# A change to a kernel

A Trainium2 kernel in raw Bass. Each change is traced through the code before it is run; then its result is given, and at the end why.

## The inputs

From the reference program:

~~~python
kernel_name = 'mk_gnn_preln_d4_gnn_r8_c96fd2'
~~~

The reference program's inputs, by name, type and shape:

~~~text
x: float32 [12500, 96]
src: int32 [200000]
dst: int32 [200000]
edge_attr_96: float32 [200000, 96]
L0_gnn_W0: float32 [2, 96, 96]
L0_gnn_b0: float32 [2, 96]
L0_gnn_W1: float32 [2, 96, 96]
L0_gnn_b1: float32 [2, 96]
L0_gnn_W2: float32 [2, 192, 96]
L0_gnn_b2: float32 [2, 96]
L1_gnn_W: float32 [96, 96]
L1_gnn_b: float32 [96]
L2_gnn_W1: float32 [96, 96]
L2_gnn_b1: float32 [96]
L2_gnn_W2: float32 [96, 96]
L2_gnn_b2: float32 [96]
L2_gnn_W3: float32 [96, 96]
L2_gnn_b3: float32 [96]
L3_gnn_Wm1: float32 [192, 96]
L3_gnn_bm1: float32 [96]
L3_gnn_Wm2: float32 [96, 96]
L3_gnn_bm2: float32 [96]
L3_gnn_Wu1: float32 [192, 96]
L3_gnn_bu1: float32 [96]
L3_gnn_Wu2: float32 [96, 96]
L3_gnn_bu2: float32 [96]
~~~

## The kernel

This version passes the check below. Parts that the changes do not touch are left out, as marked.

~~~python
from contextlib import ExitStack
import concourse.bass as bass
from concourse import mybir
F32 = mybir.dt.float32
I32 = mybir.dt.int32
I16 = mybir.dt.int16
F16 = mybir.dt.float16
BF16 = mybir.dt.bfloat16
FP8 = mybir.dt.float8e4
U8 = mybir.dt.uint8
ALU = mybir.AluOpType
ACT = mybir.ActivationFunctionType
AX = mybir.AxisListType.X
N, D = 12500, 96
E = 200000
NT = 98
NPAD = NT * 128
P = 128
TPG = 8
GE = P * TPG
GROUPS = -(-E // GE)
LAST = E - GE
MASKED = (GROUPS * GE - E) // TPG
TAIL = (GROUPS - 1) * GE
TAIL_TILES, TAIL_ROWS = -(-(E - TAIL) // P), (E - TAIL) % P
SHORT = 16 * (TPG - TAIL_TILES)
TAIL_WHOLE = TAIL + (E - TAIL) // P * P
WIN = 128
# ... lines 29 to 35 stand in the diff
TURNS, SLOTS, SIDE = 11, 8, 5
AC = 7
ACW = NT // AC * WIN
LOADS = ((0, 4), (4, 3))
LOADED = [m for m, n in LOADS]
FAR = -1.0e6
# ... lines 42 to 45 left out
WINDOWS = DB * WPB
# ... lines 47 to 58 left out
SETUP_FD = 8
SETUP_ROWS = SETUP_FD + 7
SETUP_T = SETUP_ROWS + 2 + BATCHES + 2
SETUP_EXTRA = SETUP_T + 3 + 18 + 4
SETUP_ROWI = SETUP_EXTRA + 2 + 6
SETUP_TURNED = SETUP_ROWI + 1
# ... lines 65 to 75 stand in the diff
TURN_BATCH_AT = {32 * c - 20 + (FIRST_GROUP_QUAD - 32 * c + 22) % 5 + 5 * n: (c, n) for c in range(1, BATCHES) for n in range(2)}
LEAD = 5
PW, PQ = 3 * D + 2, 3 * D
TURN_AT = 3
HALVES, UNITS = 2, 2 * TURNS
UNIT_AT = 4
# ... lines 82 to 88 stand in the diff
       "clr": (0, 1, 1, 0, 0, 0, 1), "xc": (1, 1, 2, 1, 0, 0, 1), "sq": (1, 1, 2, 1, 0, 0, 1),
       "var": (1, 1, 2, 1, 0, 0, 1), "sd": (1, 1, 2, 1, 0, 0, 1), "read": (0, 1, 1, 1, 1, 1, 1),
       "chain": (3, 3, 7, 5, 1, 1, 6), "h": (1,) * 7, "hi": (1,) * 6 + (0,), "r1": (1,) * 6 + (0,),
       "mid": (1,) * 6 + (0,), "lo": (1,) * 6 + (0,), "tab": (1,) * 7, "par": (0, 1, 1, 1, 1, 1, 0),
       "tr": (0, 0, 0, 1, 1, 1, 1), "ev": (0, 0, 0, 1, 1, 1, 1), "pq": (0,) * 6 + (1,), "pqc": (0,) * 6 + (1,),
       "xl": (0, 0, 1, 1, 0, 0, 1), "res": (0, 0, 1, 1, 0, 0, 1), "ht": (0,) * 6 + (1,), "q": (0,) * 6 + (1,)}
def build(nc, t, out):
    ctx = ExitStack()
    with ctx:
# ... lines 98 to 109 left out
        newparts = [nc.dram_tensor(f"newparts{k}", (P, NT * PQ), BF16, kind="Internal").ap() for k in range(2)]
        part_rows = [parts.rearrange("p (j q) -> (p j) q", q=PQ) for parts in newparts]
        t2 = nc.dram_tensor("t2", (T2_ROWS, 2 * P), I32, kind="Internal").ap()
        dpad = nc.dram_tensor("dpad", (1, 3 * P), I32, kind="Internal").ap()
        amat = nc.dram_tensor("amat", (DB * P * NT * WIN, 1), U8, kind="Internal").ap()
        amat_rows = amat.rearrange("(r n) a -> r (n a)", n=NT * WIN)
        AGG = sb("AGG", [D + 1, N + WIN])
        PARTS = sb("PARTS", [P, NT * PW], BF16)
        SRC = sb("SRC", [P, (GROUPS + 1) * TPG], I32)
        REL = sb("REL", [P, (GROUPS + 1) * TPG])
        GF = sb("GF", [P, PLACE * TPG * (D + 1)])
        G = GF[:, :].rearrange("p (k i f) -> p k i f", k=PLACE, i=TPG)
# ... lines 122 to 134 left out
        GP = [place.bitcast(BF16).rearrange("p (i q) -> p i q", i=TPG) for place in (
# ... lines 136 to 139 left out
        AB = [work[:, 2048 + k * ACW // 4:2048 + (k + 1) * ACW // 4].bitcast(U8) for k in range(AC)]
        AB_BYTES = work[:, 2048:2048 + AC * ACW // 4].bitcast(U8)
        DSB = [work[:, 11400 + k * (D + 1):11400 + (k + 1) * (D + 1)] for k in range(3)]
        BLK = [work[:, k:k + (NT + 1) * WIN // 4].bitcast(FP8) for k in (2048, 8232)]
        OH = [work[:, k * TPG * WIN:(k + 1) * TPG * WIN].rearrange("p (i w) -> p i w", i=TPG) for k in range(2)]
        OHB = [work[:, k * TPG * WIN // 2:(k + 1) * TPG * WIN // 2].bitcast(BF16).rearrange("p (i w) -> p i w", i=TPG)
# ... lines 146 to 166 left out
        ident = sb("ident", [P, P])
# ... lines 168 to 190 left out
        RB = sb("RB", [P, 2 * P], I32)
        LOWS = work[:, 5216:5216 + P].bitcast(I32)
# ... lines 193 to 205 left out
        FREE = [KEYC, ADDR, MULT]
# ... lines 207 to 209 left out
        WSB = [FREE[1][:, 3 * P + (3 + k) * D:3 * P + (4 + k) * D] for k in range(2)]
# ... lines 211 to 224 left out
        PS = ctx.enter_context(nc.psum_tensor("PS", [P, 8, 512], F32))
# ... lines 226 to 235 left out
        S = {name: sem(f"n_{name}") for name in PER}
        R = {name: sem(f"r_{name}") for name in PER if PER[name][1]}
# ... lines 238 to 243 left out
        p_ld = [sem(f"p_ld{m}") for m in range(AC)]
# ... lines 245 to 262 left out
        e_rows = [sem(f"e_rows{k}") for k in range(PLACE)]
        f_oh, f_sum, f_acc = (sem(n) for n in ("f_oh", "f_sum", "f_acc"))
        f_cp, f_turn = sem("f_cp"), sem("f_turn")
        s_src = sem("s_src")
        f_rows = [sem(f"f_rows{k}") for k in range(PLACE)]
# ... lines 268 to 275 left out
        d_turn = sem("d_turn")
        d_add = sem("d_add")
        x_rows = [sem("x_rows0"), sem("x_rows1")]
        x_idx, x_sub, x_oh, x_sum, x_acc = (
            sem(n) for n in ("x_idx", "x_sub", "x_oh", "x_sum", "x_acc"))
        x_ld, x_turn, x_oht, x_pre, x_rel, x_out, x_msg = (
            sem(n) for n in ("x_ld", "x_turn", "x_oht", "x_pre", "x_rel", "x_out", "x_msg"))
        TURN_B, PRE_B, OUT_B = (4, 3), ((5, 6), (2, 3)), (1, 7)
# ... lines 284 to 294 stand in the diff
        NONE = "the tables are built on the chip from destinations in range"
        def at(s, name, phase):
            return 0 if s is R else UNITS * sum(PER[name][:phase])
        def prev(s, name, phase, v):
            return v * PER[name][phase] + (at(s, name, phase) + 1)
        def this(s, name, phase, v, n=0):
            return v * PER[name][phase] + (at(s, name, phase) + n + 2)
        def done(s, name, phase):
            return at(s, name, phase) + UNITS * PER[name][phase] + 1
# ... lines 304 to 307 left out
        def tiles(half, u):
            if half == 0:
                return u * 5, 5, u * 2
            return u * 4 + SPLIT, 3 if isinstance(u, int) and u == TURNS - 1 else 4, u * 2 + 1
        def block_nodes(d):
            return (d + SPLIT if d < HEAD else d - HEAD) * WIN
# ... lines 314 to 322 stand in the diff
            return 4 if not isinstance(f, int) or f < FOURS else NT % 4
        def u3(ap, n):
            return ap[:, 0:n * D].rearrange("p (j f) -> p j f", f=D)
        def apart(phase, half, u):
            return phase > 0 and half == 1 and isinstance(u, int) and u == TURNS - 1
        def beside_last(half, u):
            return half == 1 and isinstance(u, int) and u == TURNS - 2
        def stat(s, name, phase, half, u, part):
            if isinstance(u, int) and u == TURNS - 1 and PER[name][phase] == 2:
# ... lines 332 to 343 left out
        def prod_of(bank, n):
            return PS[:, bank, 0:n * D].rearrange("p (j f) -> p j f", f=D)
        def turned_at(banks_of, j):
            return PS[0:D, banks_of[1], j * P:(j + 1) * P] if j < 4 else PS[0:D, banks_of[0], 0:P]
        def parts_of(phase, half, u):
            t0, n, _ = tiles(half, u)
            rows = (PARTS[:, bass.ds(t0 * PW, n * PW)].rearrange("p (j q) -> p j q", q=PW) if phase == 0 else
                    buffers(phase, half, u)[4][:, 0:n * PQ].rearrange("p (j q) -> p j q", q=PQ))
# ... lines 352 to 360 left out
        def _(sp):
# ... lines 362 to 366 left out
            first = (GROUPS - 1) * GE
# ... lines 368 to 403 left out
            for name, dst in (("dst", REL[:, :].bitcast(I32)), ("src", SRC[:, :])):
# ... lines 405 to 416 left out
                sp.dma_start(tail[:, TAIL_TILES:TPG],
                             t[name][0:P * (TPG - TAIL_TILES)].rearrange("(p i) -> p i", p=P)).then_inc(s_edges, 16)
            def load_pieces(d, b0, m, n):
                sp.wait_ge(d_mm, d * AC + (b0 * AC + m + n))
# ... lines 421 to 430 left out
            def new_parts(a):
                with sp.If(fast > 0):
                    for k in range(2):
                        sp.wait_ge(a_st[k], 16 * ((DB + 1 - k) // 2))
                    sp.wait_ge(S["par"], prev16(S, "par", a, UNITS - 3))
                    for m in range(AC):
                        sp.wait_ge(d_mm, a * DB * AC + m + 1)
# ... lines 438 to 461 left out
            with sp.If(fast > 0):
                sp.wait_ge(f_acc, 2 + GG)
                sp.wait_ge(d_add, 1 + DB)
# ... lines 465 to 468 left out
            sp.dma_start(degs, AGG[D:D + 1, 0:NPAD]).then_inc(s_deg, 16)
# ... lines 470 to 483 left out
            def table_window(g, k, reused=True):
# ... lines 485 to 487 left out
                sp.dma_start(QW[:, k, :], qtable[bass.ds(base, WIN), :]).then_inc(e_q[k], 16)
            def edge_loads(g, row, k):
                sp.wait_ge(e_sum, g + 1)
                if isinstance(g, int) and g == GROUPS - 1:
                    whole, rest = t["edge_attr_96"][TAIL:TAIL_WHOLE, :], t["edge_attr_96"][TAIL_WHOLE:E, :]
                    sp.dma_start(ATTR[k % 2][:, 0:(TAIL_TILES - 1) * D].rearrange("p (i f) -> p i f", f=D),
                                 whole.rearrange("(i p) f -> p i f", p=P)).then_inc(e_attr[k % 2], 16)
# ... lines 495 to 509 left out
            def turned_rows(f):
                n = fours(f)
                sp.dma_start(HT[:, 0:n * P], hturned[:, bass.ds(f * (4 * P), n * P)]).then_inc(z_ht, 16)
                sp.dma_start(XF[:, 0:n * D], xres[:, bass.ds(f * (4 * D), n * D)]).then_inc(z_xl, 16)
# ... lines 514 to 552 left out
            with sp.Else():
                edge_network(False)
                with sp.If(n_extra > 0):
                    sp.wait_ge(e_acc, 2 + GROUPS)
                    with sp.Fori(0, EXTRA) as j:
# ... lines 558 to 561 left out
                        sp.dma_start(QW[:, 0, :], qtable[bass.ds(base, WIN), :]).then_inc(x_ld, 16)
# ... lines 563 to 572 left out
        def _(pool):
# ... lines 574 to 577 left out
            pool.memset(ident[:, :], 0.0).then_inc(s_const, 1)
# ... lines 579 to 599 left out
            def gather(a, k, i, landed):
                pool.indirect_dma_start(G[:, k, i, 0:D], None, table_rows[a % 2],
                                        bass.IndirectOffsetOnAxis(ap=IDX[:, k, i:i + 1], axis=0)).then_inc(landed, 16)
# ... lines 603 to 611 left out
            def gather_tile(a, k, tile, i, landed):
                pool.indirect_dma_start(G[:, k, i, 0:D], None, table_rows[a % 2],
                                        bass.IndirectOffsetOnAxis(ap=SRC[:, tile:tile + 1], axis=0)).then_inc(landed, 16)
            def rows_of(a, g, i):
                if i == 0 and a * GG + g > 1:
                    pool.wait_ge(f_sum, a * GG + g - 1)
                if a == 0:
                    gather_tile(a, place_of(g), (DG + g) * TPG + i, i, f_rows[place_of(g)])
                else:
                    tile = (DG + g) * TPG + i
                    pool.indirect_dma_start(GP[place_of(g)][:, i, :], None, part_rows[a % 2],
                                            bass.IndirectOffsetOnAxis(ap=SRC[:, tile:tile + 1], axis=0)
                                            ).then_inc(f_rows[place_of(g)], 16)
            def tiles_of(g, groups):
# ... lines 626 to 641 left out
            def aggregation(a):
# ... lines 643 to 645 left out
                with pool.If(fast > 0):
                    if a == 1:
                        for k in range(2):
                            pool.wait_ge(a_st[k], 16 * ((DB + 1 - k) // 2))
# ... lines 650 to 658 left out
            def edge_network():
                pool.wait_ge(S["tab"], 16 * done(S, "tab", 6))
                pool.nop(nofuse=True)
                for g in range(GROUPS):
                    if g >= PLACE:
                        pool.wait_ge(e_pre, 2 * (g - PLACE + 1))
# ... lines 665 to 676 left out
        def _(act):
# ... lines 678 to 696 left out
            act.sem_inc(S["ev"], 1)
# ... lines 698 to 703 left out
            def copy_turned_parts(s, phase, half, u):
                t0, n, v = tiles(half, u)
                hts, at_banks = buffers(phase, half, u)[3], banks(phase, half, u)
# ... lines 707 to 712 left out
                last.then_inc(s["hts"], 1)
# ... lines 714 to 738 left out
            def store_rows(s, phase, half, u):
# ... lines 740 to 745 left out
                act.dma_start(tables[phase % 2][:, bass.ds(t0 * D, n * D)], h[:, 0:n * D]).then_inc(s["tab"], 16)
                if PHASES[phase] == "l2c":
                    act.dma_start(rows_dram(qtable, t0, n), u3(qb, n)).then_inc(s["q"], 16)
                if PHASES[phase] in ("l0b", "l1", "l2c"):
                    act.dma_start(xres[:, bass.ds(t0 * D, n * D)], xl[:, 0:n * D]).then_inc(s["res"], 16)
# ... lines 751 to 771 left out
            def evict(phase, half, u):
                t0, n, v = tiles(half, u)
                hts, at_banks = buffers(phase, half, u)[3], banks(phase, half, u)
# ... lines 775 to 787 left out
                last.then_inc(S["ev"], 1)
                if PHASES[phase] == "l2c":
                    act.wait_ge(S["ev"], this(S, "ev", phase, v))
                    act.dma_start(hturned[:, bass.ds(t0 * P, n * P)], hts[0:D, 0:n * P]).then_inc(S["ht"], 16)
            def load_x(phase, half, u, first=False):
# ... lines 793 to 799 left out
                if PHASES[phase] != "l0b":
                    act.dma_start(xl[:, 0:n * D], xres[:, bass.ds(t0 * D, n * D)]).then_inc(loaded, 16)
# ... lines 802 to 817 left out
            def step(s, phase, q, half, u):
                name = PHASES[phase]
                if name in ("l0a", "l0b") and q == 0:
                    copy_turned_parts(s, phase, half, u)
                if q == 0:
                    stage(s, phase, half, u)
                    clear(s, phase, half, u)
                if name in ("l0a", "l0b", "l1", "l2c") and q == 1:
                    square(s, phase, half, u)
                    root(s, phase, half, u)
                if name == "l0b" and q == 2:
                    square(s, phase, half, u, 1)
                    root(s, phase, half, u, 1)
                if name != "l2c" and q == (2 if name == "l0b" else 1):
                    store_rows(s, phase, half, u)
                    first_part(s, phase, half, u)
                if name != "l2c" and q == (3 if name == "l0b" else 2):
                    second_part(s, phase, half, u)
                if name in ("l1", "l2a", "l2b") and q == 2 or name == "l2c" and q == 1:
                    evict(phase, half, u)
                if name != "l2c" and q == (2 if name == "l0a" else 3):
                    store_parts(s, phase, half, u)
                if name == "l2c" and q == 3:
                    store_rows(s, phase, half, u)
                if q == 3:
                    next_x(phase, half, u)
# ... lines 844 to 898 left out
            def place_quad(q):
# ... lines 900 to 904 left out
                if q % QUADS == 0 and b >= 2:
                    act.wait_ge(d_mm, AC * b)
                    act.wait_ge(a_st[b % 2], 16 * (b // 2))
                    act.wait_ge(b_chk, 2 * b - 3)
                blocks = BLK[(b + 1) % 2].rearrange("p (j k) -> p j k", k=WIN)
                for w in range(4 * q, 4 * q + 4):
                    at_col = w % WPB * WN
                    act.wait_ge(b_mm, w + 1)
                    act.activation(blocks[:, :, at_col:at_col + WN],
                                   PS[:, BUILD_B[w % 3], 0:MW + WN].rearrange("p (j k) -> p j k", k=WN), ACT.Copy,
                                   saturate=False).then_inc(b_ev, 1)
            def first_pass():
                at_r = {0: (0, stage_clear), 1: (0, copy_turned_parts), 4: (0, square), 6: (0, root),
                        8: (0, rows_and_first), 10: (0, second_part), 12: (0, store_parts)}
                for q in range(DB * QUADS):
                    place_quad(q + QUADS)
                    i, r = divmod(q - FIRST_QUAD, SIDE * QUADS)
                    if i <= 0:
                        continue
                    for half, r0 in enumerate((6, 22)):
                        if r == r0 and half == 0:
                            act.wait_ge(d_add, 1 + HEAD + SIDE * i)
                        if r == r0 and half == 1:
                            act.wait_ge(f_acc, 2 + SLOTS * i + UNIT_AT - SKIP)
                        if r - r0 in at_r:
                            at_r[r - r0][1](S, 1, half, i - 1)
                act.wait_ge(d_add, 1 + DB)
                act.wait_ge(f_acc, 2 + GG)
# ... lines 933 to 939 left out
                first_part(s, phase, half, u)
            def nodes(s, phase):
                with act.Fori(0, TURNS - 1) as u:
                    for half in range(HALVES):
                        unit(s, phase, half, u)
# ... lines 945 to 967 stand in the diff
            def degrees():
                act.wait_ge(s_dv, DEGREES)
                act.activation(DINV[:, :], DEG[:, :], ACT.Sqrt).then_inc(s_rt, 1)
            def index(g, k, when, used, done, first=0):
                act.wait_ge(used, when)
                act.nop(nofuse=True)
                act.activation(IDX[:, k, :], SRC[:, bass.ds(g * TPG + first * TPG, TPG)], ACT.Copy).then_inc(done, 1)
            def indices(a):
                with act.Fori(0, GROUPS // 2) as i:
# ... lines 977 to 988 left out
            def edge_network(units):
                def group(g, k):
                    act.wait_ge(e_out, g * 2 + 2)
                    if isinstance(g, int) and g == GROUPS - 1:
                        relu(g * 2, k % 2, e_pre, e_rel, 1, TAIL_TILES * P)
# ... lines 994 to 1011 left out
            def extras(a):
                with act.If(n_extra > 0):
# ... lines 1014 to 1017 left out
                    with act.Fori(0, EXTRA) as j:
# ... lines 1019 to 1021 left out
                        act.activation(IDX[:, 0, :], SRC[:, bass.ds(g * TPG, TPG)], ACT.Copy).then_inc(x_idx, 1)
# ... lines 1023 to 1035 left out
            with act.If(fast == 0):
                act.wait_ge(f_sum, 2 + GG)
# ... lines 1038 to 1045 left out
            for a in range(1, 6):
                if a == 1:
                    for k in range(2):
                        act.wait_ge(a_st[k], 16 * ((DB + 1 - k) // 2))
# ... lines 1050 to 1073 left out
        def _(dve):
# ... lines 1075 to 1198 left out
            def edge_lists():
                dve.wait_ge(s_edges, 16 * 12)
                link(dve.tensor_copy(REL[:, :], REL[:, :].bitcast(I32)))
                every = REL[:, 0:GROUPS * TPG].rearrange("p (g i) -> p g i", i=TPG)
# ... lines 1203 to 1209 left out
            def then(s, phase, v, n, ins):
                n[0] += 1
                if phase and isinstance(v, int) and v == UNITS - 1:
                    own, first = (r_last, 0) if s is R else (n_last, sum(PER["chain"][1:phase]))
                    ins.then_inc(own, 1)
                    dve.wait_ge(own, first + n[0])
                    return
                first = 0 if s is R else at(s, "chain", phase) - sum(PER["chain"][1:phase])
                ins.then_inc(s["chain"], 1)
                dve.wait_ge(s["chain"], v * PER["chain"][phase] + (first + n[0]))
            def centred(s, phase, half, u, n, src):
# ... lines 1221 to 1224 left out
                dve.tensor_tensor(xc, src, per_node(mean, size), ALU.add).then_inc(s["xc"], 1)
            def variance(s, phase, half, u, part=0):
# ... lines 1227 to 1229 left out
                dve.reduce_sum(cols[1][:, 0:size], u3(sq, size), AX).then_inc(s["var"], 1)
# ... lines 1231 to 1248 left out
            def begin(s, phase, half, u, n, part=0):
# ... lines 1250 to 1254 left out
                if part == 0:
# ... lines 1256 to 1260 left out
                    dve.tensor_tensor(xc, prod, per_node(scale[:, bass.ds(t0, size)], size), ALU.mult
                                      ).then_inc(s["read"], 1)
                    dve.wait_ge(s["read"], this(s, "read", phase, v))
# ... lines 1264 to 1272 left out
            def finish(s, phase, half, u, n, part=0):
# ... lines 1274 to 1281 left out
                if name == "l0a":
# ... lines 1283 to 1285 left out
                    dve.sem_inc(s["read"], 1)
                    return
                if name == "l0b" and part == 0:
                    dve.tensor_tensor(xc, prod, per_node(inv, size), ALU.mult).then_inc(s["read"], 1)
                    dve.wait_ge(s["read"], this(s, "read", phase, v))
# ... lines 1291 to 1347 left out
            def step(s, phase, q, after, half, u):
                name = PHASES[phase]
                if name == "l0b":
                    if after and q in (1, 2):
                        chain(s, phase, half, u, q - 1)
                elif q == 1 and after == (name != "l2c"):
                    chain(s, phase, half, u)
                if not after:
                    return
                if name == "l2c":
                    if q == 3:
                        halves(half, u)
                    return
                if q == (3 if name == "l0b" else 2):
                    rest(s, phase, half, u)
                if q == (2 if name == "l0a" else 3):
                    third_part(s, phase, half, u)
# ... lines 1365 to 1368 left out
            def nodes(s, phase):
# ... lines 1370 to 1428 left out
            def prepare(c):
                to, low, whole, left = RB[:, 0:P], LOWS, RB[:, P:2 * P], [0]
# ... lines 1431 to 1442 left out
                to, low, whole = (ap.bitcast(F32) for ap in (to, low, whole))
# ... lines 1444 to 1449 left out
                dve.tensor_tensor(low, low, to, ALU.add).then_inc(b_prep, 1)
# ... lines 1451 to 1454 left out
            def make_quad(q):
# ... lines 1456 to 1464 left out
                slots = SLOT16[c % 2][:, 4 * q % P:4 * q % P + 4]
# ... lines 1466 to 1472 left out
            def accumulate(rows, base, sums):
                window = AGG[0:rows, bass.ds(base, WIN)]
                return dve.tensor_tensor(window, window, sums, ALU.add)
            def messages(k, v, outs, done, first=0):
                for b in range(2):
                    dve.wait_ge(outs, v + (b + 1 + first))
# ... lines 1479 to 1482 left out
            def ready(a):
                if a in (1, 2, 6):
                    dve.wait_ge(S["clr"], done(S, "clr", a))
                elif a:
                    dve.wait_ge(S["ev"], done(S, "ev", a))
            def make(g, k, when, used, done, first=0, places=PLACES, tiles_of=OH):
                dve.wait_ge(used, when)
                one_hot(tiles_of[k], REL[:, bass.ds(g * TPG + first * TPG, TPG)], places).then_inc(done, 1)
            def add(g, k, v, sums, accs, rows, net=False, first=0, dense=None):
                base = load(dve, ET.DVE, BASE_I[0:1, bass.ds(g + first, 1)], N - 1)
                dve.wait_ge(sums, v + 3)
                dve.wait_ge(accs, v + 2)
                if dense is not None:
                    dve.wait_ge(d_add, dense)
                accumulate(rows, base, EWIN if net else PS[0:rows, k, 0:WIN]).then_inc(accs, 1)
            def extras(a, rows, net=False):
                with dve.If(n_extra > 0):
                    with dve.Fori(0, EXTRA) as j:
                        v = j + (a * EXTRA + 1)
                        g = load(dve, ET.DVE, XI[0:1, bass.ds(j, 1)], GROUPS)
                        base = load(dve, ET.DVE, XI[0:1, bass.ds(j + P, 1)], N - 1)
                        dve.wait_ge(x_acc, v)
                        dve.tensor_scalar(XREL[:, :], REL[:, bass.ds(g * TPG, TPG)], SHIFT[:, bass.ds(j, 1)], None,
# ... lines 1506 to 1508 left out
                        if net:
                            dve.wait_ge(x_ld, j * 32 + 32)
                            messages(0, j * 2, x_out, x_msg)
                        dve.wait_ge(x_sum, v)
                        accumulate(rows, base, EWIN if net else PS[0:rows, 0, 0:WIN]).then_inc(x_acc, 1)
# ... lines 1514 to 1578 stand in the diff
                rows, added = D + 1, {"blocks": 0, "groups": 0}
                chains = {}
                def sum_parts(d):
                    tile = DSB[d % 3]
                    dve.wait_ge(d_mm, (d + 2) * AC)
                    dve.tensor_reduce(tile[:, 0:D], PS[:, 2 + d % 2, 0:3 * D].rearrange("p (m f) -> p f m", m=3), AX,
                                      ALU.add)
                    dve.tensor_copy(tile[:, D:D + 1], PS[:, 2 + d % 2, 3 * D:3 * D + 1]).then_inc(d_cp, 1)
                def add_block(d):
                    block_cols = AGG[0:rows, block_nodes(d):block_nodes(d) + WIN]
                    dve.wait_ge(d_turn, d + 1)
                    dve.wait_ge(f_acc, added["groups"] + 2)
                    dve.wait_ge(d_add, d + 1)
                    dve.tensor_tensor(block_cols, block_cols, PS[0:rows, 2 + d % 2, 3 * P:4 * P], ALU.add
                                      ).then_inc(d_add, 1)
                    added["blocks"] += 1
                def add_group(g):
                    add(g, 0, g, f_sum, f_acc, rows, first=DG, dense=added["blocks"] + 1)
                    added["groups"] += 1
                def make_group(g):
                    if g < GG:
                        make(g, g % 2, g + 1, f_sum, f_oh, first=DG, places=IOF[:, 0:WIN])
                def counts(b):
# ... lines 1602 to 1605 left out
                    dve.reduce_max(CM[:, b:b + 1], COUNT, AX).then_inc(b_chk, 1)
# ... lines 1607 to 1649 left out
            def can_be_fast():
                dve.wait_ge(b_chk, 2 * DB)
# ... lines 1652 to 1662 left out
            def degrees():
                dve.wait_ge(s_deg, 32)
                steps[0] = COUNTED + 5
                link(dve.tensor_scalar(RDEG[:, :], DEG[:, :], 1.0, None, ALU.max))
                link(dve.reciprocal(RDEG[:, :], RDEG[:, :]))
                link(dve.tensor_scalar(DEG[:, :], DEG[:, :], 1.0, None, ALU.add))
                assert steps[0] == DEGREES
                dve.wait_ge(s_rt, 1)
                link(dve.reciprocal(DINV[:, :], DINV[:, :]))
            def all_groups(a, rows):
                g0 = a * GROUPS
# ... lines 1674 to 1744 left out
            def last_rows(f):
# ... lines 1746 to 1749 left out
                dve.tensor_tensor(u3(HF, n), u3(XF, n), PS[:, 4, 0:n * D].rearrange("p (j f) -> p j f", f=D),
                                  ALU.add).then_inc(z_h, 1)
# ... lines 1752 to 1755 left out
            with dve.If(fast == 0):
                dve.wait_ge(f_sum, 2 + GG)
# ... lines 1758 to 1760 left out
                dve.memset(AGG[:, :], 0.0).then_inc(a_clear, 1)
# ... lines 1762 to 1781 left out
        def _(pe):
# ... lines 1783 to 1810 left out
            def unsplit(s, phase, half, u):
                t0, n, v = tiles(half, u)
                width = PW if phase == 1 else PQ
                pe.wait_ge(s["hts"], before(s, "hts", phase, half, u))
                pe.wait_ge(s["read"], before(s, "read", phase, half, u))
# ... lines 1816 to 1821 left out
            def product(s, phase, half, u):
                name = PHASES[phase]
                t0, n, v = tiles(half, u)
                hts, ags = (buffers(phase, half, u)[k] for k in (3, 7))
                sums = lambda j, rows: ags[0:rows, j * P:(j + 1) * P]
                if name in ("l0a", "l0b"):
                    pe.wait_ge(s["hts"], this(s, "hts", phase, v))
                else:
                    pe.wait_ge(s["read"], before(s, "read", phase, half, u))
                    pe.wait_ge(S["ev"], before(S, "ev", phase, half, u))
# ... lines 1832 to 1845 left out
            def turned(phase, half, u):
# ... lines 1847 to 1849 left out
                pe.wait_ge(S["read"], this(S, "read", phase, v))
# ... lines 1851 to 1853 left out
            def halves(half, u):
                t0, n, v = tiles(half, u)
                hts = buffers(6, half, u)[3]
                pe.wait_ge(S["ev"], this(S, "ev", 6, v))
# ... lines 1858 to 1875 left out
            def step(s, phase, q, after, half, u):
                name = PHASES[phase]
                if q == 0 and not after and name in ("l0a", "l0b"):
                    unsplit(s, phase, half, u)
                if q == 0 and after:
                    product(s, phase, half, u)
                if after and (q == 2 and name in ("l1", "l2a", "l2b") or q == 1 and name == "l2c"):
                    turned(phase, half, u)
                if after and q == 2 and name == "l2c":
                    halves(half, u)
# ... lines 1886 to 1889 left out
            def nodes(s, phase):
# ... lines 1891 to 1905 left out
            def first_layer(k, q, done, tiles_in=TPG):
                for b in range(-(-tiles_in // 4)):
                    bank, n = PRE_B[k][b], min(tiles_in - 4 * b, 4)
                    pe.matmul(PS[0:D, bank, 0:n * P], QW[:, q, :], OHT[k][:, b * HE:b * HE + n * P], start=True, stop=False)
                    for i in range(n):
                        last = pe.matmul(PS[0:D, bank, i * P:(i + 1) * P], G[:, q, 4 * b + i, 0:D], ident[:, :],
                                         start=False, stop=(i == n - 1))
                    last.then_inc(done, 1)
            def edge_out(v, rel, done, tiles_in=TPG):
                for b in range(-(-tiles_in // 4)):
                    pe.wait_ge(rel, v + (b + 1))
                    for i in range(4 * b, min(4 * b + 4, tiles_in)):
# ... lines 1918 to 1920 left out
            def message_sums(k, v, msg, done, tiles_in=TPG):
                for i in range(tiles_in):
                    if i % 4 == 0:
                        pe.wait_ge(msg, v + (i // 4 + 1))
                    last = pe.matmul(EWIN, MSG[:, i, :], OH[k][:, i, :], start=(i == 0), stop=(i == tiles_in - 1))
                last.then_inc(done, 1)
            def group(k, v, landed, rows_sem, oh, sums, accs, rows):
                pe.wait_ge(oh, v + 1)
                pe.wait_ge(rows_sem, landed)
                pe.wait_ge(accs, v + 1)
                window_sums(k, rows, sums)
            def all_groups(a, rows):
                with pe.Fori(0, GROUPS // 2) as i:
# ... lines 1934 to 1936 left out
                with pe.If(n_extra > 0):
                    pe.wait_ge(a_acc, 2 + (a + 1) * GROUPS)
                    with pe.Fori(0, EXTRA) as j:
                        pe.wait_ge(x_oh, j + (a * EXTRA + 1))
                        pe.wait_ge(x_rows[a // 4], j * (16 * TPG) + (a % 4 * EXTRA + 1) * 16 * TPG)
                        window_sums(0, rows, x_sum)
# ... lines 1943 to 2016 stand in the diff
                def build_window(w):
                    if w % 4 == 0:
                        pe.wait_ge(b_oh, w // 4 + 1)
                    if w >= 3:
                        pe.wait_ge(b_ev, w - 2)
# ... lines 2022 to 2024 left out
                def turn_batch(c, n, groups=0):
# ... lines 2026 to 2028 left out
                    pe.wait_ge(f_acc, groups + 2)
                    turned["batches"] += 1
                    values = LOWS if n == 0 else RB[:, P:2 * P]
                    pe.transpose(TURNED_B, values.bitcast(F32), ident[:, :]).then_inc(b_tr, 1)
                def gathered(g):
                    pe.wait_ge(f_oh, g + 1)
                    pe.wait_ge(f_rows[place_of(g)], landed(g) - (SHORT if g == GG - 1 else 0))
                    pe.wait_ge(f_acc, g + 2)
                    pe.wait_ge(b_bt, turned["batches"])
                    n = TPG if g < GG - 1 else TAIL_TILES
                    for i in range(n):
                        last = pe.matmul(PS[0:D + 1, 0, 0:WIN], G[:, place_of(g), i, 0:D + 1], OH[g % 2][:, i, :],
                                         start=(i == 0), stop=(i == n - 1))
                    last.then_inc(f_sum, 1)
                def turn_sums(d):
                    pe.wait_ge(d_cp, d + 1)
                    pe.transpose(PS[0:D + 1, 2 + d % 2, 3 * P:4 * P], DSB[d % 3], ident[:, :]).then_inc(d_turn, 1)
                def beside(q):
                    d, k = divmod(q, QUADS)
                    if k == 3 and d:
                        turn_sums(d - 1)
                    at_group, late = divmod(q - FIRST_GROUP_QUAD, 5)
# ... lines 2051 to 2066 left out
                for d in range(DB):
                    pe.wait_ge(b_ev, WPB * (d + 1))
                    if d >= 2:
                        pe.wait_ge(d_add, d)
# ... lines 2071 to 2083 left out
                pe.transpose(PS[0:1, 7, 0:P], col[:, 5:6], ident[:, :]).then_inc(s_pe, 1)
                turn_sums(DB - 1)
                pe.wait_ge(d_add, 1 + DB)
                pe.wait_ge(s_ones, 1)
                last_units(S, 1)
            def edge_network(units):
                def hidden_layer(g, k, quad):
                    pe.wait_ge(e_oht, g + 1)
                    pe.wait_ge(e_q[k % 4], quad * 16 + (k // 4 + 1) * 16)
                    short = SHORT if isinstance(g, int) and g == GROUPS - 1 else 0
                    pe.wait_ge(e_rows[k % 4], quad * (16 * TPG) + ((k // 4 + 1) * 16 * TPG - short))
                    first_layer(k % 2, k % 4, e_pre, tiles_of(g))
                def tiles_of(g):
# ... lines 2097 to 2197 left out
~~~

## The check

Each version is built for the chip and then run in the instruction-level simulator with its race detector on. The run must end, and the outputs must be finite and agree with the reference within bounds. A version can fail by a data race, a semaphore race, a deadlock, NaN or inf, wrong values, a read of memory that it has not written, or a refusal by the build. The simulator fills memory that was never written with NaN and refuses most reads of bytes that still belong to an earlier tile.

## Change 1, to the kernel above

~~~diff
--- before.py
+++ after.py
@@ -29,7 +29,7 @@
 EXTRA = (N - 1) // WIN
 SPLIT = 55
 DB = 57
-DG = 112
+DG = 113
 HEAD, SKIP = DB - SPLIT, DG - 108
 GG = GROUPS - DG
 DT = DG * TPG
@@ -65,11 +65,11 @@
 SETUP_DONE = SETUP_TURNED + 6 + 3 + 3 + 2 + 4 + 4 + 2 + 6
 COUNTED = SETUP_DONE + 4
 DEGREES = COUNTED + 5 + 3
-SHARE = [range(SIDE * AC * k // SLOTS, SIDE * AC * (k + 1) // SLOTS) for k in range(SLOTS)]
-LAST_AT = (0, 6, 12, 17, 22, 27, 31, 34, 35)
-LAST_SHARE = [range(LAST_AT[k], LAST_AT[k + 1]) for k in range(SLOTS)]
-FIRST_AT = {(1, 3): (0, 3, 6, 9, 13, 20, 27, 35, 42), (2, 4): (0, 3, 6, 9, 11, 18, 25, 33, 49)}[HEAD, SKIP]
-FIRST_SHARE = [range(FIRST_AT[k], FIRST_AT[k + 1]) for k in range(SLOTS)]
+PIECES_FIRST, PIECES_TENTHS = 10, 48
+def pieces_before(t):
+    if t <= SKIP:
+        return 0
+    return min(DB * AC, PIECES_FIRST + (t - 1 - SKIP) * PIECES_TENTHS // 10)
 PLACE = 4
 FIRST_QUAD = HEAD * QUADS
 FIRST_GROUP_QUAD = FIRST_QUAD + 5 * SKIP
@@ -82,7 +82,19 @@
 LATE = 3
 FOURS = NT // 4
 UT = 5
-SLOT_OF = (0, UNIT_AT)
+def unit_slots():
+    slots, free = {}, 0
+    for u in range(TURNS - 1):
+        done = (HEAD + SIDE * (u + 1)) * AC + TURN_AT + 1
+        first = max(free, next(t for t in range(TURNS * SLOTS) if pieces_before(t + 1) >= done))
+        second = max(first + 4, (u + 1) * SLOTS + UNIT_AT)
+        slots[0, u], slots[1, u] = first, second
+        free = second + 3
+    return slots
+UNIT_SLOTS = unit_slots()
+def units_in(t):
+    return [(half, u, t - UNIT_SLOTS[half, u]) for u in range(TURNS - 1) for half in range(HALVES)
+            if 0 <= t - UNIT_SLOTS[half, u] < 4]
 PHASES = ("in", "l0a", "l0b", "l1", "l2a", "l2b", "l2c")
 PRODUCT_AFTER = {"l0b": 1, "l1": 1, "l2a": 1, "l2b": 1, "l2c": 0}
 PER = {"uns": (0, 1, 1, 0, 0, 0, 0), "ags": (0, 1, 1, 1, 1, 1, 1), "hts": (0, 1, 1, 0, 0, 0, 0), "out": (0, 1, 1, 1, 1, 1, 1),
@@ -284,11 +296,10 @@
         EWIN = PS[0:D, OUT_B[0], 4 * D:4 * D + WIN]
         PLACES = PS[:, 7, 4 * D:4 * D + WIN]
         TURNED_B = PS[:, 0, 3 * P:4 * P]
-        DENSE_B, DENSE_T = (2, 3, 2, 3, 5), (0, 1, 0, 1, 2)
-        def dense_at(b, start):
-            if not start:
-                return b % SIDE
-            return SIDE - 1 if b == SIDE + HEAD - 1 else b % 2
+        def dense_bank(d):
+            return 2 + d % 2
+        def dense_tile(d):
+            return DSB[d % 2]
         EPLACES = PS[:, 0, 0:WIN]
         ESTART = PS[:, 0, WIN:WIN + GROUPS]
         HE = GE // 2
@@ -314,9 +325,8 @@
         def place_of(g):
             return (g + SKIP) % PLACE
         def landed(g, passes=0):
-            whole = (g + SKIP) // PLACE + (place_of(g) >= SKIP)
-            every = -(-(GG + SKIP - place_of(g)) // PLACE) - (place_of(g) < SKIP)
-            return (passes * every + whole) * 16 * TPG
+            every = -(-(GG - g % PLACE) // PLACE)
+            return (passes * every + g // PLACE + 1) * 16 * TPG
         def rows_dram(ap, t0, n):
             return ap[bass.ds(t0 * P, n * P), :].rearrange("(j p) f -> p j f", p=P)
         def fours(f):
@@ -945,23 +955,15 @@
                 last_x(phase)
                 last_units(s, phase)
             def beside(a):
-                def turn(i, start=False):
-                    for s in range(SLOTS):
-                        for half in range(HALVES):
-                            q = s - SLOT_OF[half]
-                            if start or not 0 <= q < 4:
-                                continue
-                            if q == 0 and half == 0:
-                                act.wait_ge(d_add, i * SIDE + (a * DB + HEAD + 1))
-                            if q == 0 and half == 1:
-                                act.wait_ge(f_acc, i * SLOTS + (a * GG + UNIT_AT - SKIP + 2))
-                            step(S, a + 1, q, half, i - 1)
-                turn(0, start=True)
                 if a == 1:
                     degrees()
-                with act.Fori(1, TURNS - 1) as i:
-                    turn(i)
-                turn(TURNS - 1)
+                for t in range(TURNS * SLOTS):
+                    for half, u, q in units_in(t):
+                        if q == 0 and half == 0:
+                            act.wait_ge(d_add, a * DB + HEAD + SIDE * (u + 1) + 1)
+                        if q == 0 and half == 1:
+                            act.wait_ge(f_acc, a * GG + SLOTS * (u + 1) + UNIT_AT - SKIP + 2)
+                        step(S, a + 1, q, half, u)
                 act.wait_ge(d_add, 1 + (a + 1) * DB)
                 act.wait_ge(f_acc, 2 + (a + 1) * GG)
                 last_units(S, a + 1, True)
@@ -1514,65 +1516,56 @@
                     dve.wait_ge(x_acc, (a + 1) * EXTRA + 1)
             def beside(a):
                 g0, b0 = a * GG, a * DB
-                def sum_parts(d, b):
-                    bank, tile = DENSE_B[b], DSB[DENSE_T[b]]
+                def sum_parts(d):
+                    bank, tile = dense_bank(d), dense_tile(d)
                     dve.wait_ge(d_mm, d * AC + (b0 + 2) * AC)
                     dve.tensor_reduce(tile[:, 0:D], PS[:, bank, 0:3 * D].rearrange("p (m f) -> p f m", m=3), AX,
                                       ALU.add).then_inc(d_cp, 1)
-                def add_block(d, b, nodes, windows):
-                    block_cols = AGG[0:D, bass.ds(nodes, WIN)]
+                def add_block(d, windows):
+                    block_cols = AGG[0:D, block_nodes(d):block_nodes(d) + WIN]
                     dve.wait_ge(d_turn, d + (b0 + 1))
                     dve.wait_ge(f_acc, windows + (g0 + 2))
                     dve.wait_ge(d_add, d + (b0 + 1))
-                    dve.tensor_tensor(block_cols, block_cols, PS[0:D, DENSE_B[b], 3 * P:4 * P], ALU.add).then_inc(d_add, 1)
-                def window(i, s, more):
-                    g = i * SLOTS + (s - SKIP)
+                    dve.tensor_tensor(block_cols, block_cols, PS[0:D, dense_bank(d), 3 * P:4 * P], ALU.add
+                                      ).then_inc(d_add, 1)
+                def window(t):
+                    g = t - SKIP
                     dve.wait_ge(f_sum, g + (g0 + 3))
-                    dve.tensor_reduce(WSB[s % 2], PS[:, s % 2, 0:3 * D].rearrange("p (m f) -> p f m", m=3), AX,
+                    dve.tensor_reduce(WSB[t % 2], PS[:, t % 2, 0:3 * D].rearrange("p (m f) -> p f m", m=3), AX,
                                       ALU.add).then_inc(f_cp, 1)
-                    if more:
-                        make(g + 2, s % 2, g + (g0 + 3), f_sum, f_oh, first=DG, tiles_of=OHB)
+                    if g + 2 < GG:
+                        make(g + 2, t % 2, g + (g0 + 3), f_sum, f_oh, first=DG, tiles_of=OHB)
                 def add_window(g, k, blocks):
                     base = load(dve, ET.DVE, BASE_I[0:1, bass.ds(g + DG, 1)], N - 1)
                     dve.wait_ge(f_turn, g + (g0 - GG + 1))
                     dve.wait_ge(f_acc, g + (g0 + 2))
                     dve.wait_ge(d_add, blocks + (b0 + 1))
                     accumulate(D, base, PS[0:D, k, 3 * P:4 * P]).then_inc(f_acc, 1)
-                def turn(i, start=False, last=False):
-                    added = i * SIDE + (HEAD - 1) if not start else 0
-                    share = FIRST_SHARE if start else LAST_SHARE if last else SHARE
-                    for s in range(SLOTS):
-                        more = not (last and s > SLOTS - 3)
-                        if not (start and s <= SKIP):
-                            add_window(i * SLOTS + (s - 1 - SKIP), (s - 1) % 2, added)
-                        for half in range(HALVES):
-                            if not start and 0 <= s - SLOT_OF[half] < 4:
-                                step(S, a + 1, s - SLOT_OF[half], False, half, i - 1)
-                        for q in share[s]:
-                            b, m = divmod(q, AC)
-                            d = b if start else i * SIDE + (b + HEAD)
-                            if m == TURN_AT and not (start and b == 0):
-                                nodes = block_nodes(d - 1) if start else (i * SIDE + (b - 1)) * WIN
-                                windows = max(0, s - SKIP) if start else i * SLOTS + (s - SKIP)
-                                add_block(d - 1, dense_at(b - 1, start), nodes, windows)
-                                added = added + 1
-                            if m == AC - 1:
-                                sum_parts(d, dense_at(b, start))
-                        if not (start and s < SKIP):
-                            window(i, s, more)
-                        for half in range(HALVES):
-                            if not start and 0 <= s - SLOT_OF[half] < 4:
-                                step(S, a + 1, s - SLOT_OF[half], True, half, i - 1)
+                def slot(t):
+                    pieces = range(pieces_before(t), pieces_before(t + 1))
+                    blocks = max(0, (pieces_before(t) - TURN_AT - 1) // AC)
+                    if t > SKIP:
+                        add_window(t - 1 - SKIP, (t - 1) % 2, blocks)
+                    for half, u, q in units_in(t):
+                        step(S, a + 1, q, False, half, u)
+                    for piece in pieces:
+                        d, m = divmod(piece, AC)
+                        if m == TURN_AT and d:
+                            add_block(d - 1, max(0, t - SKIP))
+                        if m == AC - 1:
+                            sum_parts(d)
+                    if t >= SKIP:
+                        window(t)
+                    for half, u, q in units_in(t):
+                        step(S, a + 1, q, True, half, u)
                 for k in range(2):
                     make(k, (k + SKIP) % 2, g0 + 2, f_sum, f_oh, first=DG, tiles_of=OHB)
                 ready(a)
-                turn(0, start=True)
-                if a == 1:
-                    degrees()
-                with dve.Fori(1, TURNS - 1) as i:
-                    turn(i)
-                turn(TURNS - 1, last=True)
-                add_block(DB - 1, SIDE - 1, block_nodes(DB - 1), GG - 1)
+                for t in range(TURNS * SLOTS):
+                    if a == 1 and t == SLOTS:
+                        degrees()
+                    slot(t)
+                add_block(DB - 1, GG - 1)
                 add_window(GG - 1, (SLOTS - 1) % 2, DB)
                 last_units(S, a + 1)
             def first_pass():
@@ -1943,74 +1936,73 @@
             def with_dense(a):
                 g0, b0 = a * GG, a * DB
                 piece_tiles = NT // AC
-                def gathered(i, s, last_turn):
-                    v = i * SLOTS + (g0 + s - SKIP)
-                    pe.wait_ge(f_oh, v + 1)
-                    short = 0 if s % PLACE != PLACE - 1 else SHORT * (a + (last_turn and s == SLOTS - 1))
-                    pe.wait_ge(f_rows[s % PLACE], i * (SLOTS // PLACE * 16 * TPG) + (landed(s - SKIP, a) - short))
-                    pe.wait_ge(f_acc, v + 1)
-                    tiles_in = TAIL_TILES if last_turn and s == SLOTS - 1 else TPG
+                def gathered(t):
+                    g = t - SKIP
+                    pe.wait_ge(f_oh, g0 + g + 1)
+                    short = 0 if t % PLACE != PLACE - 1 else SHORT * (a + (g == GG - 1))
+                    pe.wait_ge(f_rows[t % PLACE], landed(g, a) - short)
+                    pe.wait_ge(f_acc, g0 + g + 1)
+                    tiles_in = TAIL_TILES if g == GG - 1 else TPG
                     for n in range(tiles_in):
-                        last = pe.matmul(PS[:, s % 2, 0:PQ], OHB[s % 2][:, n, :], GP[s % PLACE][:, n, :],
+                        last = pe.matmul(PS[:, t % 2, 0:PQ], OHB[t % 2][:, n, :], GP[t % PLACE][:, n, :],
                                          start=(n == 0), stop=(n == tiles_in - 1))
                     last.then_inc(f_sum, 1)
-                def turn_window(i, s):
-                    pe.wait_ge(f_cp, i * SLOTS + (g0 - GG + s - SKIP + 1))
-                    pe.transpose(PS[0:D, s % 2, 3 * P:4 * P], WSB[s % 2], ident[:, :]).then_inc(f_turn, 1)
-                def piece(d, b, m):
+                def turn_window(t):
+                    pe.wait_ge(f_cp, g0 - GG + t - SKIP + 1)
+                    pe.transpose(PS[0:D, t % 2, 3 * P:4 * P], WSB[t % 2], ident[:, :]).then_inc(f_turn, 1)
+                def piece(d, m):
                     if m in LOADED:
                         pe.wait_ge(d_ld[m], d * 16 + (b0 - DB + 1) * 16)
                     if m == 0:
                         pe.wait_ge(d_add, d + b0)
-                    if isinstance(d, int) and d == 0:
+                    if d == 0:
+                        pe.wait_ge(d_add, b0 + 1)
                         pe.wait_ge(p_ld[m], 16 * a)
                     pe.nop(nofuse=True)
                     for jj in range(piece_tiles):
                         j = m * piece_tiles + jj
-                        last = pe.matmul(PS[:, DENSE_B[b], 0:PQ], AB[m][:, jj * WIN:(jj + 1) * WIN].bitcast(FP8),
+                        last = pe.matmul(PS[:, dense_bank(d), 0:PQ], AB[m][:, jj * WIN:(jj + 1) * WIN].bitcast(FP8),
                                          PARTS[:, j * PQ:j * PQ + PQ], start=(j == 0), stop=(j == NT - 1))
                     last.then_inc(d_mm, 1)
-                def turn_sums(d, b):
+                def turn_sums(d):
                     pe.wait_ge(d_cp, d + (b0 + 1))
-                    pe.transpose(PS[0:D, DENSE_B[b], 3 * P:4 * P], DSB[DENSE_T[b]][:, 0:D], ident[:, :]).then_inc(d_turn, 1)
-                def turn(i, start=False, last_turn=False):
-                    share = FIRST_SHARE if start else LAST_SHARE if last_turn else SHARE
-                    for s in range(SLOTS):
-                        for half in range(HALVES):
-                            if not start and s == SLOT_OF[half]:
-                                step(S, a + 1, 0, False, half, i - 1)
-                        for q in share[s]:
-                            b, m = divmod(q, AC)
-                            d = b if start else i * SIDE + (b + HEAD)
-                            if m == TURN_AT and not (start and b == 0):
-                                turn_sums(d - 1, dense_at(b - 1, start))
-                            if start and q == AC:
-                                pe.wait_ge(S["read"], done(S, "read", a))
-                                name = "hts" if a < 3 else "ev"
-                                pe.wait_ge(S[name], done(S, name, a))
-                            piece(d, dense_at(b, start), m)
-                            if q == share[s][0] and not (start and s <= SKIP):
-                                if s:
-                                    turn_window(i, s - 1)
-                                else:
-                                    turn_window(i - 1, SLOTS - 1)
-                            if q == share[s][0] + PRODUCT_AFTER[PHASES[a + 1]] and not start:
-                                for half in range(HALVES):
-                                    if s == SLOT_OF[half] + 1:
-                                        step(S, a + 1, 0, True, half, i - 1)
-                        if not (start and s < SKIP):
-                            gathered(i, s, last_turn)
-                        for half in range(HALVES):
-                            q = s - SLOT_OF[half]
-                            if start or not 1 <= q < 4:
-                                continue
-                            step(S, a + 1, q, True, half, i - 1)
-                turn(0, start=True)
-                with pe.Fori(1, TURNS - 1) as i:
-                    turn(i)
-                turn(TURNS - 1, last_turn=True)
-                turn_sums(DB - 1, SIDE - 1)
-                turn_window(TURNS - 1, SLOTS - 1)
+                    pe.transpose(PS[0:D, dense_bank(d), 3 * P:4 * P], dense_tile(d)[:, 0:D], ident[:, :]
+                                 ).then_inc(d_turn, 1)
+                def slot(t):
+                    for half, u, q in units_in(t):
+                        if q == 0:
+                            step(S, a + 1, 0, False, half, u)
+                    first, end = pieces_before(t), pieces_before(t + 1)
+                    for p in range(first, end):
+                        d, m = divmod(p, AC)
+                        if m == TURN_AT and d:
+                            turn_sums(d - 1)
+                        if p == AC:
+                            pe.wait_ge(S["read"], done(S, "read", a))
+                            name = "hts" if a < 3 else "ev"
+                            pe.wait_ge(S[name], done(S, name, a))
+                        piece(d, m)
+                        if p == first and t > SKIP:
+                            turn_window(t - 1)
+                        if p == min(first + PRODUCT_AFTER[PHASES[a + 1]], end - 1):
+                            products(t)
+                    if first == end:
+                        if t > SKIP:
+                            turn_window(t - 1)
+                        products(t)
+                    if t >= SKIP:
+                        gathered(t)
+                    for half, u, q in units_in(t):
+                        if q > 0:
+                            step(S, a + 1, q, True, half, u)
+                def products(t):
+                    for half, u, q in units_in(t):
+                        if q == 1:
+                            step(S, a + 1, 0, True, half, u)
+                for t in range(TURNS * SLOTS):
+                    slot(t)
+                turn_sums(DB - 1)
+                turn_window(TURNS * SLOTS - 1)
                 pe.wait_ge(d_add, 1 + b0 + DB)
                 last_units(S, a + 1)
             def first_pass():
~~~

### Trace

1. The diff, hunk by hunk.
   - `DG` goes from 112 to 113. That moves `SKIP` from 4 to 5, `GG` from 84 to 83, `DT` by 8 tiles and `FIRST_GROUP_QUAD` by 5. `HEAD` stays 2.
   - The share tables become `pieces_before`.
   - `SLOT_OF` becomes `UNIT_SLOTS`/`units_in`.
   - Dense banks go from 2,3,5 to `2 + d % 2`, and tiles to `DSB[d % 2]`.
   - `landed` is recounted.
   - `beside` on act and dve and `with_dense` on pe are unrolled over 88 slots, on semaphores d_mm, d_cp, d_turn, d_add, f_sum, f_cp, f_turn, f_acc, f_oh and f_rows.

2. Do groups fit slots? 88 - 5 = 83 = `GG`. The last group is 82, at t = 87. Groups 0..112 are 115712 edges. The dense blocks cover 57*128 = 7296 nodes, and at 16 edges per node these hold about 116736 edges, so the dense edges end near node 7232. The margin is 64 nodes against a spread near 14, and `fast` has a fallback.

3. Does the piece count close?
   - `pieces_before(5)` = 0, (6) = 10, (7) = 14, (86) = 394, (87) = 398, (88) = min(399, 403) = 399. All 57*7 pieces are issued once.
   - Slots 6 to 86 hold 4 or 5 pieces and slot 87 holds one.
   - The removed `FIRST_AT` dictionary had no key (2, 5), and nothing printed reads it any more.

4. Unit slots. `done` = 35u + 53.
   - u=0: first 14, second 18. u=1: 22, 26. u=2: 29, 33. u=3: 36, 40. u=4: 44, 48.
   - u=5: 51, 55. u=6: 58, 62. u=7: 65, 69. u=8: 73, 77. u=9: 80, 84, whose q=3 falls in slot 87.
   - All forty steps fit. New is an overlap at slots 29, 36, 51, 58, 65 and 80: q=3 of half 1 and q=0 of the next half 0.

5. Is that overlap ordered? `units_in` lists the smaller u first, so act does `store_parts`/`next_x` of v-1 and then waits d_add and does q=0 of v. On dve, q=0 has no printed work, and q=3 of v-1 comes before the q=1 chain of v in slot 30, so the chain counter stays in order. On pe, `unsplit` of v opens the slot and waits for `before` of hts and read, which belong to steps in earlier slots. No cycle appears. The `buffers` and `before` bodies are left out.

6. Does act's d_add wait meet its increment? For u=0 it needs 7 blocks. Block 6 is added at piece 7*7+3 = 52, and `pieces_before(15)` = 53, so slot 14 adds it without needing act. For half 1, f_acc must hold 2 + 8(u+1) - 1. At slot 8(u+1)+4, dve has added t - 5 = 8(u+1) - 1 windows at the slot's start. The next group starts near tile 56+4(u+1), one tile beyond the unit's end at 55+4(u+1). The wait is sufficient.

7. Dve bookkeeping. `blocks` = (pieces_before(t) - 4)//7 counts the d ≥ 1 with 7d+3 below the bound. t=6 gives 0, and t=7 gives 10//7 = 1, since piece 10 added block 0 in slot 6. At the end, windows 0..81 are in, so `add_block(DB - 1, GG - 1)` waits for exactly 82. `add_window(82, 1, 57)` uses bank 1, which is 87 % 2.

8. Dense bank reuse. `piece` with m=0 waits `d_add` ≥ d + b0, so with base 1 blocks up to d-2 are added, and d-2 is the last user of that bank. Block 56 now ends in bank 2, where block 0 of the next pass starts. `pe.wait_ge(d_add, b0 + 1)` holds it until the former pass is wholly added. `turn_sums(d-1)` waits d_cp before it writes columns 3P on. `sum_parts(d)` rewrites `DSB[d % 2]` only after `add_block(d-1)` saw d_turn, which follows the transpose of d-2.

9. Does group 0 of a pass collide with the last window? Group 0 now sits at t=5, bank 1, and for a of 2 and up the former pass's window 82 also sat in bank 1. `pe.wait_ge(f_acc, g0 + g + 1)` is one short of covering it. Slot 5, however, issues pieces 0..9 before `gathered(5)`, and p == 7 has `pe.wait_ge(S["read"], done(S, "read", a))`. That read count includes the last unit, and act starts the last units only after `act.wait_ge(f_acc, 2 + (a + 1) * GG)` (2 + GG in the first pass). The chain f_acc, act, product, dve read, pe orders the bank. The trap is closed by another wait than the expected one.

10. Do the gather places collide the same way? Group 0 goes to place (0+5)%4 = 1, last used by group 80. Pool waits f_sum ≥ a*83 - 1, which with base 2 covers only groups up to 79. Pass a's rows come from `part_rows[a % 2]`, whose last tiles are stored by the last units after that same f_acc wait, with all sums finished. The pool wait on those stores is partly left out (lines 650 to 658), but any src needs all of them. Group 4 waits a*83 + 3, which covers group 0 of its own pass.

11. `landed`. Group 0 gives 1 and group 4 gives 2. The totals per g%4 are 21, 21, 21, 20, which sum to 83. Short group 82 is at place 87%4 = 3, the place whose count loses `SHORT * a` in later passes, plus one at t = 87. In the first pass `landed(g) - SHORT` serves group 82 alone. The counts agree.

12. One-hots. `make(k, (k + SKIP) % 2, ...)` puts group 0 in OHB[1] and group 1 in OHB[0], and `gathered` reads OHB[t % 2], so t=5 reads 1. `make(g + 2, t % 2)` waits f_sum = g0+g+3, after group g has consumed it. `WSB[t % 2]` is rewritten only after f_turn of its former window.

13. Products. l2c has dve's chain at slot start (q=1) and pe's product after the first piece. That piece needs only additions of earlier slots: the addition required at m=0 comes four pieces before it. `turn_window(t-1)` needs f_cp of the former slot. `min(first + PRODUCT_AFTER, end - 1)` always fires in slots with pieces. Slots 0 to 4 have no unit and no window.

14. First pass. `QUADS` is not printed, but 5*QUADS/8 = 5 quads per group suggests 8. `FIRST_GROUP_QUAD` then goes from 36 to 41, and group 82 lands at quad 451 of 456, as group 83 did. The `TURN_BATCH_AT` residues mod 5 do not change. act's wait for 8i-1 groups needs quad 36+40i, before its own quad 38+40i.

15. `degrees`: act runs it before slot 0, dve before slot 8. The first unit step is at slot 14, so both ends meet. Integer u reaches `beside_last` at u=9 only, as before. No value 10 arises in `units_in`, so the special cases of the last unit stay with `last_units`.

16. Weighing. Every printed count balances. The riskiest new access is `gathered(5)` writing bank 1 after window 82, closed by the read wait at `p == AC`. What remains is in left-out lines: buffer sharing at slot 29, array sizes that depend on `DT`, and the pool's pass start. The forecast is a pass.

Verdict before the run: it passes the check (chance of passing: 77 in 100).

### Result

The version passed the check. It also gave the right result on a Trainium2 chip.

## Why change 1 passed

A near version deadlocked:

~~~text
DeadlockException: Deadlock detected!
simulate(): machine quiescent with 13 timeline(s) still parked — deadlock:
  Core 0: PL waits for PE, PE waits for PL.
  The program has branches, so an instruction said to be still to come may never run.
  Core 0: PL is stuck at I-1999 (RegisterMove, just before kernel.py:624): f_sum (Sem209) is 5 and must be >= 6. PE I-51154 (Matmult, kernel.py:2032) would add 1, but comes 8 instructions after I-51146, where PE is stuck; 494 more instructions would add to it.
  Core 0: PE is stuck at I-51146 (EventSemaphore, just before kernel.py:2032): f_rows0 (Sem214) is 128 and must be >= 256. PL I-2000 (DMACopy, kernel.py:624) would add 16, but comes
~~~

From that version to this one (the hunks that bear on the fault; 4 others are left out):

~~~diff
--- before.py
+++ after.py
@@ -326,7 +326,6 @@
             return (g + SKIP) % PLACE
         def landed(g, passes=0):
-            whole = (g + SKIP) // PLACE + (place_of(g) >= SKIP)
-            every = -(-(GG + SKIP - place_of(g)) // PLACE) - (place_of(g) < SKIP)
-            return (passes * every + whole) * 16 * TPG
+            every = -(-(GG - g % PLACE) // PLACE)
+            return (passes * every + g // PLACE + 1) * 16 * TPG
         def rows_dram(ap, t0, n):
             return ap[bass.ds(t0 * P, n * P), :].rearrange("(j p) f -> p j f", p=P)
~~~

The easiest place to break was the count of gathered rows once `SKIP` became 5 with `PLACE` at 4. `place_of` puts groups 0 to 3 on places 1, 2, 3 and 0. Each is the first use of its place, so each needs 16 * 8 = 128.

The near version's `whole = (g + SKIP) // PLACE + (place_of(g) >= SKIP)` gives 1 for groups 0 to 2, but 8 // 4 = 2 for group 3. The message shows this: `f_rows0` is 128 and must be >= 256, while `f_sum` is 5, its base 2 plus groups 0, 1 and 2. PL needs 6, which is `a * GG + g - 1` for group 7, the next user of place 0. That DMA would raise `f_rows0`, but its wait needs group 3 summed, so each side waits for the other.

The present line, `(passes * every + g // PLACE + 1) * 16 * TPG`, gives 1 for group 3 and 2 for group 7. `every` gives 21, 21, 21 and 20 for g % 4 = 0 to 3, in all 83 = `GG`. With `SKIP` 4 the old line gave the right counts. The rule comes from the code: a wait may ask only for increments that can come before it. The message confirms it.

The trace in hindsight. Step 11 decided it: it counts landings by g % 4 and reaches 21, 21, 21, 20. It tried groups 0 and 4, though not group 3, where the near version's count broke.

Step 4 is false in "All forty steps fit": 10 values of u, 2 halves and 4 values of q make 80. Its slot numbers recount correctly.

The pass settles for these inputs the doubts left by `buffers`, `before` and the pool's pass start (steps 5 and 10), and `QUADS` in step 14, all resting on left-out lines or a guess. Step 2's spread of nodes was an estimate. The chip's right result is a separate run, and shows no fault there either.

To carry over. When a change shifts the offset that maps groups to rotating buffers, recount the semaphore target for the first group on every buffer, above all when the offset passes the number of buffers.
